# A change to a kernel

A Trainium2 kernel in raw Bass. Each change is traced through the code before it is run; then its result is given, and at the end why.

## The inputs

From the reference program:

~~~python
kernel_name = 'mk_xattn_ffn_d1_seqx_r2_7a6f9c'
~~~

The reference program's inputs, by name, type and shape:

~~~text
x: float32 [8, 1024, 512]
ctx_2048: float32 [8, 1601, 1024]
mask_BxS2_if0: int32 [8, 1601]
L0_xattn_W_in: float32 [512, 512]
L0_xattn_b_in: float32 [512]
L0_xattn_g_res: float32 [512]
L0_xattn_g_init: float32 [1024]
L0_ffn_Wq: float32 [512, 512]
L0_ffn_Wk: float32 [512, 512]
L0_ffn_Wv: float32 [512, 512]
L0_ffn_Wqa: float32 [512, 64]
L0_ffn_Wqb: float32 [64, 512]
L0_ffn_Wka: float32 [512, 64]
L0_ffn_Wkb: float32 [64, 512]
L0_ffn_Wg1a: float32 [512, 16]
L0_ffn_Wg1b: float32 [16, 512]
L0_ffn_bg1: float32 [512]
L0_ffn_Wg2a: float32 [512, 16]
L0_ffn_Wg2b: float32 [16, 512]
L0_ffn_bg2: float32 [512]
L0_ffn_We: float32 [512, 4]
L0_ffn_Wga: float32 [512, 64]
L0_ffn_Wgb: float32 [64, 512]
L0_ffn_norm_w: float32 [64]
L0_ffn_Wo: float32 [512, 512]
~~~

## The kernel

This version passes the check below. Parts that the changes do not touch are left out, as marked.

~~~python
import math
from contextlib import ExitStack
import concourse.bass as bass
from concourse import mybir
ALU = mybir.AluOpType
ACT = mybir.ActivationFunctionType
AX = mybir.AxisListType
F32 = mybir.dt.float32
BF16 = mybir.dt.bfloat16
I32 = mybir.dt.int32
F32R = mybir.dt.float32r
LOOP_FROM, UNROLL = 4, 2
P = 128
D = 512
KC = D // P
H, DK = 8, 64
PAIRS = H // 2
NE = 4
SLOTS = 1 + NE
LORA, GLR = 64, 16
LN_EPS = 1e-5
RMS_EPS = 1e-5
NORMALIZER = 16.0
SCALE = DK ** -0.5
LOGP = -0.001
B_COEF = math.exp(LOGP)
WEIGHTS = 2 + 3 * KC
SELECTED = 12
SMALL = 5 + 5 + 5 + 2
LN_A = math.log(-math.expm1(LOGP))
def xattn_ffn(nc, x, ctx_in, lens, w_in, b_in, g_res, g_init, wq, wk, wv, wqa, wqb, wka, wkb,
              wg1a, wg1b, bg1, wg2a, wg2b, bg2, we, wga, wgb, norm_w, wo, out):
    B, S, _ = x.shape
    PLEN, DG = ctx_in.shape[1], ctx_in.shape[2]
    TB = S // P
    NT = B * TB
    LC = -(-PLEN // P)
    LCF = PLEN // P
    TAIL = PLEN - LCF * P
    NCOL = B * LC
# ... lines 41 to 44 left out
    with stack:
        def sb(name, shape, dt=F32):
            return stack.enter_context(nc.sbuf_tensor(name, shape, dt))
        def sem(name):
            return stack.enter_context(nc.semaphore(name))
        bank = [stack.enter_context(nc.psum_tensor(f"bank{i}", [P, D], F32)) for i in range(8)]
# ... lines 51 to 62 left out
        keep = sb("keep", [P, NT + UNROLL])
        wq_hi, wk_hi, wv_hi, w_in_hi = (sb(n, [P, KC, D], F32R) for n in ("wq_hi", "wk_hi", "wv_hi", "w_in_hi"))
        wq_lo, wk_lo, wv_lo, w_in_lo = (sb(n, [P, KC, D], F32R) for n in ("wq_lo", "wk_lo", "wv_lo", "w_in_lo"))
        wo_s = sb("wo_s", [P, KC, D])
        low_hi, low_lo = (sb(n, [P, KC, 2 * P + NE], F32R) for n in ("low_hi", "low_lo"))
        we_s = sb("we_s", [P, KC, NE])
        w_up_hi, w_up_lo = (sb(n, [P, 2, D], F32R) for n in ("w_up_hi", "w_up_lo"))
        g_res_s = sb("g_res_s", [P, KC])
        b_in_s = sb("b_in_s", [P, D])
        g_init_s = sb("g_init_s", [P, D])
# ... lines 73 to 88 left out
        rs2 = sb("rs2", [P, 2])
        xhat_hi = sb("xhat_hi", [P, KC, P], F32R)
        xhat_lo = sb("xhat_lo", [P, KC, P], F32R)
        tri_bound = sb("tri_bound", [P, P], BF16)
        dist = sb("dist", [P, P])
        decay_w = sb("decay_w", [P, P])
        dist_p = decay_w
        carry_y = sb("carry_y", [P, P])
        in_past = sb("in_past", [P, P])
        w_depool, w_carry = decay_w, carry_y
        depool = sb("depool", [P, 2, D])
        resid = sb("resid", [P, D])
        x1 = sb("x1", [P, D])
        xn_hi = sb("xn_hi", [P, KC, P], F32R)
        xn_lo = sb("xn_lo", [P, KC, P], F32R)
# ... lines 104 to 121 left out
        q1 = sb("q1", [P, D])
        k1 = sb("k1", [P, D])
        q2 = sb("q2", [P, D])
        v = sb("v", [P, 2, D])
        v_e = sb("v_e", [P, NE, D])
        gate_l = sb("gate_l", [P, 3, D])
        g_norm = sb("g_norm", [P, D])
# ... lines 129 to 131 left out
        k2_exp = sb("k2_exp", [P, D])
        k2_sum = sb("k2_sum", [P, H])
        k2_rec = sb("k2_rec", [P, H])
        k2_fac = sb("k2_fac", [P, H])
        e1p = sb("e1p", [P, D])
        e1m = sb("e1m", [P, D])
        e2p = sb("e2p", [P, D])
        e2m = sb("e2m", [P, D])
        dec = sb("dec", [P, 2, 2, PAIRS, SLOTS])
        dec_first = sb("dec_first", [P, 2, PAIRS, SLOTS])
        kt1 = sb("kt1", [P, 2, D])
        kt2 = sb("kt2", [P, D])
        q1_t = sb("q1_t", [P, PAIRS, P])
        k1_t = sb("k1_t", [P, PAIRS, P])
        q2_t = sb("q2_t", [P, PAIRS, P])
        k2_t = sb("k2_t", [P, PAIRS, P])
        att1 = sb("att1", [P, 2, PAIRS, P])
        att2 = sb("att2", [P, 2, PAIRS, P])
        state = sb("state", [P, PAIRS, SLOTS, DK])
# ... lines 151 to 153 left out
        o_rs = sb("o_rs", [P, H])
        o_n = sb("o_n", [P, D])
        o_sq = o_n
        o_t = sb("o_t", [P, KC, P])
        ctx_bin = o_n[:, :].bitcast(BF16)
        ones, mean_of, mean_of_q = mask2[:, 0, :], mask2[:, 1, :], cum_mat2[:, :]
        lens_rows = in_past[:, :].bitcast(I32)
# ... lines 161 to 168 left out
        ends = scratch[1][:, 1, 0:NCOL].rearrange("p (b c) -> p b c", b=B)
        wrapped = scratch[1][:, 2, 0:NCOL]
        hi_no = scratch[1][:, 3, 0:NCOL]
        w_stage = [[g_norm, q2, q1, k1], [x1, e1p, e1m, e2p], [o, resid, q1_t[:, :, :].rearrange("p a t -> p (a t)"), k2_exp]]
        w_low = kt1[:, :, :].rearrange("p a n -> p (a n)").rearrange("p (c n) -> p c n", c=KC)
        w_in_rows = ctx[:, :, :].rearrange("p a n -> p (a n)").rearrange("p (c n) -> p c n", c=KC)
        lo_no = scratch[2][:, 0, 0:NCOL]
# ... lines 176 to 178 left out
        before = scratch[3][:, 0, 0:NT].rearrange("p (b t) -> p b t", b=B)
# ... lines 180 to 214 left out
        res_out = [sem(f"res_out{j}") for j in range(2)]
        def moved(eng, semaphores, tile, par):
            if not isinstance(tile, int) or tile >= 0:
                eng.wait_ge(semaphores[par], (tile - par) * 8 + 16)
        def at(eng, semaphore, tile):
            if isinstance(tile, int):
                if tile < 0:
                    return
                tile = min(tile, NT - 1)
            eng.wait_ge(semaphore, tile + 1)
        def summed(eng, tile, parts=2 * NE + 1):
            eng.wait_ge(s["o_sum"], (2 * NE + 1) * tile + parts)
        def heads(a):
            return a.rearrange("p (h d) -> p h d", h=H)
        def over_heads(col):
            return col.unsqueeze(2).to_broadcast([P, H, DK])
        def run(eng, step):
            for i in range(LOOP_FROM):
                step(i, i % UNROLL)
            with eng.Fori(LOOP_FROM, NT, UNROLL) as i:
                for u in range(UNROLL):
                    step(i + u, u)
            for i in range(NT, NT + 2):
                step(i, i % UNROLL)
        def live(tile):
            return not isinstance(tile, int) or 0 <= tile < NT
        block = stack.enter_context(nc.Block())
        @block.sync
        def _(sp):
            sp.wait_ge(s["consts_made"], 1)
            for b in range(B):
                sp.dma_start(lens_i[b * LCF:(b + 1) * LCF, :],
                             lens[b, 0:LCF * P].rearrange("(c k) -> c k", k=P)).then_inc(s["lens_in"], 16)
            sp.dma_start(lens_i[B * LCF:NCOL, 0:TAIL], lens[:, LCF * P:PLEN]).then_inc(s["lens_in"], 16)
            for dst, src in ((w_in_rows, w_in), (wo_s, wo)):
                sp.dma_start(dst[:, :, :], src.rearrange("(c p) n -> p c n", p=P)).then_inc(s["weights_in"], 16)
            for stage, src in zip(w_stage, (wq, wk, wv)):
                for k in range(KC):
                    sp.dma_start(stage[k][:, :], src[k * P:(k + 1) * P, :]).then_inc(s["weights_in"], 16)
            def load_x(t, par):
                at(sp, s["resid_made"], t - 2)
                sp.dma_start(xs[:, par, :], x_rows[bass.ds(t * P, P), :]).then_inc(x_in[par], 16)
            def load_ctx(t, par):
                at(sp, s["dep_made"], t - 2)
                at(sp, s["ctx_sq"], t - 2)
                row = sp.value_load(first_row[0:1, bass.ds(t, 1)], min_val=0, max_val=B * PLEN - P)
                sp.dma_start(ctx[:, par, :], ctx_rows[bass.ds(row, P), :]).then_inc(ctx_loaded[par], 16)
            load_x(0, 0)
            sp.wait_ge(s["tables_ready"], 1)
            sp.wait_ge(s["w_in_turned"], 1)
            load_ctx(0, 0)
            def step(i, u):
                if not isinstance(i, int) or i + 1 < NT:
                    load_ctx(i + 1, 1 - u)
                    load_x(i + 1, 1 - u)
                if live(i - 2):
                    at(sp, s["res_made"], i - 2)
                    sp.dma_start(out_rows[bass.ds((i - 2) * P, P), :], x1_late[:, u, :]).then_inc(res_out[u], 16)
            for i in range(LOOP_FROM):
                step(i, i % 2)
            with sp.Fori(LOOP_FROM, NT - 2, 2) as i:
                for u in range(2):
                    step(i + u, u)
            for i in range(NT - 2, NT + 2):
                step(i, i % 2)
            for par in range(2):
                moved(sp, res_out, NT - 2 + par, par)
        @block.gpsimd
        def _(pool):
# ... lines 284 to 296 left out
            g.memset(keep[:, :], 1.0)
            g.memset(w_low[:, :, :], 0.0)
            g.memset(state[:, :, :, :], 0.0)
            g.memset(depool[:, 1, :], 0.0)
            g.iota(row_no[:, :], pattern=[[0, 1]], base=1, channel_multiplier=1,
                   allow_small_or_imprecise_dtypes=True)
            g.iota(rank[:, :], pattern=[[-1, NE]], base=NE, channel_multiplier=0,
# ... lines 304 to 308 left out
            g.iota(row_start, pattern=[[PLEN, B], [0, TB]], base=0, channel_multiplier=0,
                   allow_small_or_imprecise_dtypes=True).then_inc(s["consts_made"], 1)
            pool.wait_ge(s["consts_made"], 1)
            done = 0
            def then(ins):
                nonlocal done
                done += 1
                ins.then_inc(s["consts_selected"], 1)
                pool.wait_ge(s["consts_selected"], done)
# ... lines 318 to 337 left out
            def step(i, u):
# ... lines 339 to 352 left out
                if live(a):
# ... lines 354 to 356 left out
                    moved(pool, res_out, b - 2, pb)
                    g.tensor_tensor(xs[:, pa, :], xs[:, pa, :], b_in_s[:, :], ALU.add).then_inc(s["xb_made"], 1)
                if live(c):
                    at(pool, s["sig_made"], c)
                    at(pool, s["g_normed"], c)
                    at(pool, s["o_gated_made"], c - 1)
                    g.tensor_tensor(g_silu[:, :], g_norm[:, :], sig, ALU.mult).then_inc(s["silu_made"], 1)
                if live(c):
                    for j, one, two in ((0, s["a1e_masked"], s["a2e_masked"]), (1, s["a1o_masked"], s["a2o_masked"])):
# ... lines 366 to 369 left out
                if live(b):
                    if not live(a):
                        at(pool, s["x1_made"], b)
                        moved(pool, res_out, b - 2, pb)
                    g.tensor_copy(x1_late[:, pb, :], x1[:, :]).then_inc(s["x1_moved"], 1)
                if live(c):
                    at(pool, s["o_sq_made"], c)
# ... lines 377 to 380 left out
                if live(b):
# ... lines 382 to 384 left out
                    at(pool, s["k1_turned"], b - 1)
                    g.tensor_tensor(kt1[:, pb, :], k1[:, :], e1m[:, :], ALU.mult).then_inc(s["kt1_made"], 1)
                    at(pool, s["gt2_exped"], b)
                    at(pool, s["k2_exped"], b)
                    at(pool, s["kt2_made"], b - 1)
                    g.tensor_tensor(e2m[:, :], k2_exp[:, :], e2m[:, :], ALU.mult).then_inc(s["k2d_made"], 1)
                if live(a):
                    at(pool, s["dep_copied"], a)
                    at(pool, s["x1_made"], a - 1)
                    g.tensor_tensor(resid[:, :], depool[:, pa, :], g_init_s[:, :], ALU.mult).then_inc(s["dep_scaled"], 1)
                    at(pool, s["dep_scaled"], a)
                    at(pool, s["xb_made"], a)
                    g.tensor_tensor(resid[:, :], resid[:, :], xs[:, pa, :], ALU.add).then_inc(s["resid_made"], 1)
                    at(pool, s["x1_var"], a)
                    g.tensor_tensor(rs2[:, pa:pa + 1], var2[:, :], minus_half[:, 0:1], ALU.pow).then_inc(s["x1_rs"], 1)
                if live(c):
                    at(pool, s["state_added"], c)
# ... lines 402 to 406 left out
        def _(act):
            sc = nc.scalar
            sc.preload_act_table_set("natural_log_exp_and_others")
            sc.dma_start(g_res_s[:, :], g_res.rearrange("(c p) -> p c", p=P),
                         allow_slow_non_contiguous=True).then_inc(s["small_in"], 16)
            sc.dma_start(b_in_s[:, :], b_in.unsqueeze(0).to_broadcast([P, D])).then_inc(s["small_in"], 16)
            sc.dma_start(g_init_s[:, :], g_init[0:D].unsqueeze(0).to_broadcast([P, D])).then_inc(s["small_in"], 16)
            sc.dma_start(norm_s[:, :], norm_w.unsqueeze(0).to_broadcast([P, DK])).then_inc(s["small_in"], 16)
            sc.dma_start(we_s[:, :, :], we.rearrange("(c p) n -> p c n", p=P)).then_inc(s["small_in"], 16)
            act.wait_ge(s["consts_made"], 1)
            for c0, w, src in ((0, LORA, wqa), (LORA, LORA, wka), (P, LORA, wga), (P + 64, GLR, wg1a),
                               (P + 96, GLR, wg2a)):
                sc.dma_start(w_low[:, :, c0:c0 + w], src.rearrange("(c p) n -> p c n", p=P)).then_inc(s["small_in"], 16)
            for r0, h, src in ((0, 0, wqb), (64, 0, wkb), (0, 1, wgb), (64, 1, wg1b), (96, 1, wg2b)):
                sc.dma_start(w_up_rows[r0:r0 + src.shape[0], h, :], src).then_inc(s["small_in"], 16)
            for r0, src in ((64 + GLR, bg1), (96 + GLR, bg2)):
                sc.dma_start(w_up_rows[r0:r0 + 1, 1, :], src.unsqueeze(0)).then_inc(s["small_in"], 16)
            act.wait_ge(s["small_in"], 16 * SMALL)
            sc.copy(w_up_hi[:, :, :], w_up_rows[:, :, :]).then_inc(s["weights_rounded"], 1)
            for n, (stage, hi) in enumerate(zip(w_stage, (wq_hi, wk_hi, wv_hi))):
                for k in range(KC):
                    act.wait_ge(s["centred"], n * KC + k + 1)
                    sc.copy(hi[:, k, :], stage[k][:, :]).then_inc(s["weights_rounded"], 1)
            act.wait_ge(s["centred"], 3 * KC + 1)
            sc.copy(low_hi[:, :, 0:2 * P], w_low)
            sc.copy(low_hi[:, :, 2 * P:2 * P + NE], we_s[:, :, :]).then_inc(s["weights_rounded"], 1)
            def step(i, u):
                a, b, c = i, i - 1, i - 2
                pa, pb, pc = u, 1 - u, u
                if live(a):
                    moved(act, ctx_loaded, a, pa)
                    at(act, s["ctx_var"], a - 1)
                    at(act, s["o_turned"], a - 3)
                    sc.activation(ctx_bin, ctx[:, pa, :], ACT.Square, accum_out=ctx_ss[:, :]).then_inc(s["ctx_sq"], 1)
                if live(b):
                    at(act, s["l_sub_made"], b)
# ... lines 443 to 452 left out
                if live(a):
                    at(act, s["xhat_turned"], a)
                    at(act, s["w_made"], a - 1)
                    sc.copy(xhat_hi[:, :, :], bank[0][:, :].rearrange("p (c t) -> p c t", c=KC)).then_inc(s["xhat_t_made"], 1)
                    at(act, s["dist_pos"], a)
                    at(act, s["dep_made"], a - 1)
                    sc.activation(decay_w[:, :], dist_p[:, :], ACT.Exp, scale=LN_A).then_inc(s["decay_made"], 1)
                    sc.activation(carry_y[96:P, :], dist[96:P, :], ACT.Exp, scale=LN_A,
                                  bias=carry_bias[96:P, :]).then_inc(s["carry_made"], 1)
                if live(b):
                    at(act, s["q1_made"], b)
                    at(act, s["qt1_made"], b - 1)
                    sc.mul(q1[:, :], bank[7][:, :], rs2[:, pb:pb + 1]).then_inc(s["q1_copied"], 1)
                    at(act, z_min[2], b)
                    sc.activation(gate_l[:, 2, :], gate_l[:, 2, :], ACT.Exp).then_inc(z_exp[2], 1)
                    at(act, z_exp[2], b)
# ... lines 469 to 471 left out
                    at(act, s["qt2_made"], b - 1)
                    sc.mul(q2[:, :], bank[4][:, :], fac_q[:, 0:1]).then_inc(s["q2_copied"], 1)
                    at(act, s["k1_made"], b)
                    at(act, s["kt1_made"], b - 1)
                    sc.mul(k1[:, :], bank[3][:, :], rs2[:, pb:pb + 1]).then_inc(s["k1_copied"], 1)
                    at(act, z_min[0], b)
                    sc.activation(gate_l[:, 0, :], gate_l[:, 0, :], ACT.Exp).then_inc(z_exp[0], 1)
                    at(act, z_exp[0], b)
# ... lines 480 to 484 left out
                    at(act, s["k2_subbed"], b)
                    sc.activation(k2_exp[:, :], k2_exp[:, :], ACT.Exp).then_inc(s["k2_exped"], 1)
                    at(act, l_made[2], b)
                    at(act, s["silu_made"], b - 1)
                    sc.activation(sig, gate_l[:, 2, :], ACT.Exp, scale=-1.0).then_inc(s["sig_made"], 1)
                if live(b):
                    at(act, s["gt1_made"], b)
                    at(act, s["q1_turned"], b - 1)
                    at(act, s["kt1_made"], b - 1)
                    sc.activation(e1p[:, :], bank[0][:, :], ACT.Exp)
                    sc.activation(e1m[:, :], bank[0][:, :], ACT.Exp, scale=-1.0).then_inc(s["gt1_exped"], 1)
                    at(act, s["gt2_made"], b)
                    at(act, s["q2_turned"], b - 1)
# ... lines 498 to 503 left out
                    sc.activation(o_sq[:, :], o[:, :], ACT.Square).then_inc(s["o_sq_made"], 1)
                if live(a):
                    at(act, s["dep_made"], a)
                    at(act, s["dep_scaled"], a - 2)
                    sc.copy(depool[:, pa, :], bank[5][:, :]).then_inc(s["dep_copied"], 1)
                if live(b):
                    at(act, s["v_made"], b)
                    at(act, s["kvd_made"], b - 2)
# ... lines 512 to 523 left out
                    for j in range(2):
                        last = sc.activation(dv[:, :, j, 1:SLOTS],
                                      bank[2][:, 8:8 + 2 * PAIRS * NE].rearrange("p (a j s) -> p a j s", a=PAIRS, j=2)[:, :, j, :],
                                      ACT.Exp)
                    last.then_inc(s["dec_exped"], 1)
                if live(c):
                    at(act, s["o_turned"], c)
                    at(act, s["y_made"], c - 1)
                    sc.copy(o_t[:, :, :], bank[4][:, :].rearrange("p (c t) -> p c t", c=KC)).then_inc(s["o_t_made"], 1)
                if live(b):
                    at(act, s["q1_turned"], b)
                    at(act, s["o_made"], b - 1)
                    sc.copy(q1_t[:, :, :], bank[3][:, :].rearrange("p (a t) -> p a t", a=PAIRS)).then_inc(s["q1_t_made"], 1)
                    at(act, s["k1_turned"], b)
                    sc.copy(k1_t[:, :, :], bank[6][:, :].rearrange("p (a t) -> p a t", a=PAIRS)).then_inc(s["k1_t_made"], 1)
                if live(b):
                    at(act, s["q2_turned"], b)
                    sc.copy(q2_t[:, :, :], bank[5][:, :].rearrange("p (a t) -> p a t", a=PAIRS)).then_inc(s["q2_t_made"], 1)
                if live(a):
                    at(act, s["xn_turned"], a)
                    at(act, s["v_made"], a - 1)
                    turned = bank[1][:, :].rearrange("p (c t) -> p c t", c=KC)
                    sc.copy(xn_hi[:, :, :], turned).then_inc(s["xn_hi_made"], 1)
                if live(b):
                    at(act, s["k2_turned"], b)
                    sc.copy(k2_t[:, :, :], bank[0][:, :].rearrange("p (a t) -> p a t", a=PAIRS)).then_inc(s["k2_t_made"], 1)
            run(act, step)
        @block.tensor
        def _(pe):
# ... lines 553 to 558 left out
            mm(bank[1][:, 0:NCOL], triu[:, :], lens_t, start=True, stop=True)
            mm(bank[2][:, 0:NCOL], ones, lens_t, start=True, stop=True).then_inc(s["lens_summed"], 1)
            for b in range(B):
                pe.wait_ge(s["hot_ready"], b + 1)
# ... lines 563 to 566 left out
            pe.wait_ge(s["counts_ready"], 1)
            mm(bank[4][:, 0:NT], ones, bound[:, 0:NT], start=True, stop=True).then_inc(s["totals_ready"], 1)
            pe.wait_ge(s["weights_in"], 16 * WEIGHTS)
            for n, (stage, mean) in enumerate(zip(w_stage, (mean_of_q, mean_of, mean_of))):
                for k in range(KC):
# ... lines 572 to 589 left out
            def rows(j):
                return slice(DK * j, DK * j + DK)
            def turn(bk, src):
                for k in range(KC):
                    last = te.transpose(bank[bk][:, k * P:(k + 1) * P], src[:, k * P:(k + 1) * P], ident[:, :])
                return last
            def product(bk, lhs_t, w):
                for k in range(KC):
                    last = mm(bank[bk][:, :], lhs_t[:, k, :], w[:, k, :], start=(k == 0), stop=(k == KC - 1))
                return last
            def times(dst, x_hi, x_lo, w_hi, w_lo, k):
                mm(dst, x_hi[:, k, :], w_hi[:, k, :], start=(k == 0), stop=False)
                mm(dst, x_hi[:, k, :], w_lo[:, k, :], start=False, stop=False)
                return mm(dst, x_lo[:, k, :], w_hi[:, k, :], start=False, stop=(k == KC - 1))
            def step(i, u):
                a, b, c = i, i - 1, i - 2
                pa, pb, pc = u, 1 - u, u
                def attention(kt, qt, bk, pr):
                    for j in range(2):
                        last = mm(bank[bk + j][:, pr * P:(pr + 1) * P], kt[rows(j), pr, :], qt[rows(j), pr, :],
                                  start=True, stop=True)
                    return last
                if live(c):
                    at(pe, s["q1_t_made"], c)
                    at(pe, s["k1_t_made"], c)
                    for pr in range(PAIRS):
                        last = attention(k1_t, q1_t, 3, pr)
                    last.then_inc(s["a1_made"], 1)
                if live(b):
                    at(pe, s["xn_lo_made"], b)
# ... lines 620 to 623 left out
                if live(c):
                    at(pe, s["q2_t_made"], c)
                    at(pe, s["k2_t_made"], c)
                    at(pe, s["o_t_made"], c - 1)
                    for pr in range(PAIRS):
                        last = attention(k2_t, q2_t, 5, pr)
                    last.then_inc(s["a2_made"], 1)
                if live(b):
                    at(pe, s["low_out"], b)
# ... lines 633 to 636 left out
                if live(a):
                    moved(pe, x_in, a, pa)
                    at(pe, s["k2_t_made"], a - 2)
                    turn(0, xs[:, pa]).then_inc(s["xhat_turned"], 1)
                    at(pe, s["tri_made"], a)
                    at(pe, s["xn_lo_made"], a - 1)
                    mm(bank[1][:, 0:P], ones_b[:, :], tri_bound[:, :], start=True, stop=True).then_inc(s["cum_made"], 1)
                if live(b):
                    at(pe, s["x1_made"], b)
# ... lines 646 to 648 left out
                def head_cols(pr, j):
                    return slice((2 * pr + j) * DK, (2 * pr + j + 1) * DK)
                def dense(j):
                    for pr in range(PAIRS):
                        last = mm(bank[6][:, head_cols(pr, j)], q1_t[rows(j), pr, :], state[rows(j), pr, 0, :],
                                  start=(j == 0 and pr == 0), stop=(j == 1), skip_group_check=True)
                    return last
                def own(pr, j):
                    mm(bank[6][:, head_cols(pr, j)], att1[:, j, pr, :], v[:, pc, head_cols(pr, j)],
                       start=False, stop=(j == 0), skip_group_check=True)
                def routed(half, banks):
                    for pr in (2 * half, 2 * half + 1):
                        for j in range(2):
                            last = mm(bank[banks[j]][:, (pr % 2) * NE * DK:(pr % 2 + 1) * NE * DK], q2_t[rows(j), pr, :],
                                      state[rows(j), pr, 1:SLOTS, :], start=True, stop=True)
                    return last
                def up(half, parts):
                    for n, (x_part, w_part) in enumerate(((up_hi, w_up_hi), (up_hi, w_up_lo), (up_lo, w_up_hi))):
                        for bk, at_row, height in parts:
                            last = mm(bank[bk][:, :], x_part[at_row:at_row + height, half * P:(half + 1) * P],
                                      w_part[at_row:at_row + height, half, :], start=(n == 0), stop=(n == 2))
                    return last
# ... lines 671 to 677 left out
                def keys_and_own(k):
                    if live(b):
                        last = times(bank[3][:, :], xn_hi, xn_lo, wk_hi, wk_lo, k)
                        if k == KC - 1:
                            last.then_inc(s["k1_made"], 1)
                    if live(c):
                        if k % 2 == 0:
                            pe.wait_ge(s["att_summed"], 2 * c + 1 + k // 2)
                        own(2 * (k % 2), k // 2)
                        own(2 * (k % 2) + 1, k // 2)
# ... lines 688 to 713 left out
                if live(b):
                    at(pe, l_made[0], b)
                    mm(bank[0][:, :], cum_mat[:, :], gate_l[:, 0, :], start=True, stop=True).then_inc(s["gt1_made"], 1)
                if live(c):
                    at(pe, s["q2_copied"], c + 1)
                    at(pe, s["k2_subbed"], c + 1)
                    routed(1, (4, 5)).then_inc(s["o_made"], 1)
                if live(b):
                    at(pe, l_made[1], b)
                    mm(bank[1][:, :], cum_mat2[:, :], gate_l[:, 1, :], start=True, stop=True).then_inc(s["gt2_made"], 1)
                if live(b):
                    if live(c):
# ... lines 726 to 741 left out
                if live(a):
                    at(pe, s["dep_w_made"], a)
                    at(pe, s["dep_copied"], a - 1)
                    mm(bank[5][:, :], w_depool[:, :], ctx[:, pa, 0:D], start=True, stop=False)
                    mm(bank[5][:, :], w_carry[96:P, :], depool[96:P, 1 - pa, :], start=False, stop=True,
                       tile_position=(96, 0)).then_inc(s["dep_made"], 1)
                if live(c):
                    for bk, prs, made in ((4, (0, 1), s["kv0_made"]), (5, (2, 3), s["kv1_made"])):
# ... lines 750 to 761 left out
                for k in range(KC):
                    if k == KC - 1 and live(c):
                        at(pe, s["o_n_made"], c)
                        at(pe, s["kv0_added"], c)
                        turn(4, o_n).then_inc(s["o_turned"], 1)
                    if live(a):
                        last = times(bank[7][:, :], xhat_hi, xhat_lo, w_in_hi, w_in_lo, k)
                        if k == KC - 1:
                            last.then_inc(s["w_made"], 1)
                    if live(c):
                        for j in range(2):
# ... lines 773 to 776 left out
                if live(b):
                    at(pe, s["qt1_made"], b)
                    at(pe, s["v_copied"], b)
                    turn(3, e1p).then_inc(s["q1_turned"], 1)
                    at(pe, s["kt1_made"], b)
                    at(pe, s["state_added"], b - 1)
                    turn(6, kt1[:, pb]).then_inc(s["k1_turned"], 1)
                if live(b):
                    at(pe, s["qt2_made"], b)
                    at(pe, s["dep_copied"], b + 1)
                    at(pe, s["kv1_added"], b - 1)
                    turn(5, e2p).then_inc(s["q2_turned"], 1)
                if live(c):
                    at(pe, s["o_t_made"], c)
                    at(pe, s["dec_exped"], c + 1)
                    product(2, o_t, wo_s).then_inc(s["y_made"], 1)
                if live(a):
                    at(pe, s["x1_made"], a)
                    at(pe, s["gt2_exped"], a - 1)
                    turn(1, x1).then_inc(s["xn_turned"], 1)
                if live(b):
                    at(pe, s["kt2_made"], b)
                    at(pe, s["gt1_exped"], b)
                    turn(0, kt2).then_inc(s["k2_turned"], 1)
            run(pe, step)
        @block.vector
        def _(dve):
            ve = nc.vector
            n = 0
            def then(ins):
                nonlocal n
                n += 1
                ins.then_inc(s["prologue_step"], 1)
                dve.wait_ge(s["prologue_step"], n)
# ... lines 811 to 816 left out
            def by_batch(ap):
                return ap[:, 0:B * LCF].rearrange("p (b c) -> p b c", b=B), ap[:, B * LCF:NCOL].unsqueeze(2)
# ... lines 819 to 854 left out
            for k in range(KC):
                ve.scalar_tensor_tensor(w_stage[0][k][:, :], w_stage[0][k][:, :], SCALE, bank[0][:, :], ALU.mult,
                                        ALU.subtract).then_inc(s["centred"], 1)
            for w in (1, 2):
                dve.wait_ge(s["means_made"], w + 1)
                for k in range(KC):
                    ve.tensor_tensor(w_stage[w][k][:, :], w_stage[w][k][:, :], bank[w][:, :],
                                     ALU.subtract).then_inc(s["centred"], 1)
            dve.wait_ge(s["means_made"], 4)
            ve.tensor_tensor(w_low, w_low, bank[3][:, 0:2 * P].unsqueeze(1).to_broadcast([P, KC, 2 * P]), ALU.subtract)
            ve.tensor_tensor(we_s[:, :, :], we_s[:, :, :],
                             bank[3][:, 2 * P:2 * P + NE].unsqueeze(1).to_broadcast([P, KC, NE]),
                             ALU.subtract).then_inc(s["centred"], 1)
            for w, (stage, hi, lo) in enumerate(zip(w_stage, (wq_hi, wk_hi, wv_hi), (wq_lo, wk_lo, wv_lo))):
                for k in range(KC):
                    dve.wait_ge(s["weights_rounded"], w * KC + k + 2)
                    ve.tensor_tensor(lo[:, k, :], stage[k][:, :], hi[:, k, :].bitcast(F32), ALU.subtract)
            ve.tensor_tensor(w_up_lo[:, :, :], w_up_rows[:, :, :], w_up_hi[:, :, :].bitcast(F32), ALU.subtract)
            dve.wait_ge(s["weights_rounded"], 3 * KC + 2)
            ve.tensor_tensor(low_lo[:, :, 0:2 * P], w_low, low_hi[:, :, 0:2 * P].bitcast(F32), ALU.subtract)
            then(ve.tensor_tensor(low_lo[:, :, 2 * P:2 * P + NE], we_s[:, :, :],
                                  low_hi[:, :, 2 * P:2 * P + NE].bitcast(F32), ALU.subtract))
            dve.wait_ge(s["small_in"], 16 * SMALL)
            ve.tensor_scalar(g_init_s[:, :], g_init_s[:, :], B_COEF, None, ALU.mult)
            dve.wait_ge(s["w_in_turned"], 1)
            for k in range(KC):
# ... lines 881 to 893 left out
            def step(i, u):
                a, b, c = i, i - 1, i - 2
                pa, pb, pc = u, 1 - u, u
                if live(a):
                    moved(dve, x_in, a, pa)
                    ve.bn_stats(stat[:, :], xs[:, pa, :]).then_inc(s["x_stats"], 1)
                    at(dve, s["cum_made"], a - 1)
                    ve.tensor_scalar(tri_bound[:, :], triu_b[:, :], bound[:, bass.ds(a, 1)], None,
# ... lines 902 to 1055 left out
                    ve.tensor_tensor(e1p[:, :], q1[:, :], e1p[:, :], ALU.mult).then_inc(s["qt1_made"], 1)
# ... lines 1057 to 1085 left out
                if live(b):
# ... lines 1087 to 1092 left out
                    at(dve, s["kv1_made"], b - 1)
                    ve.tensor_tensor(heads(kt2[:, :]), heads(e2m[:, :]), over_heads(k2_fac[:, :]),
                                     ALU.mult).then_inc(s["kt2_made"], 1)
                if live(a):
                    at(dve, s["w_made"], a)
                    at(dve, s["resid_made"], a)
                    at(dve, s["x1_moved"], a - 1)
                    at(dve, s["xn_turned"], a - 1)
                    ve.scalar_tensor_tensor(x1[:, :], bank[7][:, :], rs_a[:, 0:1], resid[:, :], ALU.mult,
                                            ALU.add).then_inc(s["x1_made"], 1)
                    at(dve, s["x1_made"], a)
                    ve.bn_stats(stat2[:, :], x1[:, :]).then_inc(s["x1_stats"], 1)
                    at(dve, s["x1_stats"], a)
                    at(dve, s["x1_var"], a - 1)
                    ve.memset(idle[:, :], 0.0)
                    ve.bn_aggr(mv2[:, :], stat2[:, :]).then_inc(s["x1_mean"], 1)
                    at(dve, s["x1_mean"], a)
                    at(dve, s["x1_rs"], a - 1)
                    ve.tensor_scalar(var2[:, :], mv2[:, 1:2], LN_EPS, None, ALU.add).then_inc(s["x1_var"], 1)
                if live(c):
                    at(dve, s["y_made"], c)
                    at(dve, s["x1_moved"], c)
                    ve.tensor_tensor(x1_late[:, pc, :], bank[2][:, :], x1_late[:, pc, :], ALU.add).then_inc(s["res_made"], 1)
                if live(a):
                    at(dve, s["xn_hi_made"], a)
                    ve.tensor_tensor(xn_lo[:, :, :], bank[1][:, :].rearrange("p (c t) -> p c t", c=KC),
                                     xn_hi[:, :, :].bitcast(F32), ALU.subtract).then_inc(s["xn_lo_made"], 1)
            run(dve, step)
_INS = ['x', 'ctx_2048', 'mask_BxS2_if0', 'L0_xattn_W_in', 'L0_xattn_b_in', 'L0_xattn_g_res', 'L0_xattn_g_init',
        'L0_ffn_Wq', 'L0_ffn_Wk', 'L0_ffn_Wv', 'L0_ffn_Wqa', 'L0_ffn_Wqb', 'L0_ffn_Wka', 'L0_ffn_Wkb',
        'L0_ffn_Wg1a', 'L0_ffn_Wg1b', 'L0_ffn_bg1', 'L0_ffn_Wg2a', 'L0_ffn_Wg2b', 'L0_ffn_bg2', 'L0_ffn_We',
        'L0_ffn_Wga', 'L0_ffn_Wgb', 'L0_ffn_norm_w', 'L0_ffn_Wo']
def kernel(**inputs):
# ... lines 1126 to 1130 left out
    for name in _INS:
        a = np.ascontiguousarray(inputs[name])
        arrays[f"in_{name}"] = a
        args.append(nc.dram_tensor(f"in_{name}", a.shape, mybir.dt.from_np(a.dtype), kind="ExternalInput").ap())
    out = nc.dram_tensor("out", inputs["x"].shape, F32, kind="ExternalOutput").ap()
# ... lines 1136 to 1139 left out
~~~

## The check

Each version is built for the chip and then run in the instruction-level simulator with its race detector on. The run must end, and the outputs must be finite and agree with the reference within bounds. A version can fail by a data race, a semaphore race, a deadlock, NaN or inf, wrong values, a read of memory that it has not written, or a refusal by the build. The simulator fills memory that was never written with NaN and refuses most reads of bytes that still belong to an earlier tile. The race detector takes semaphore waits and drains, with what follows from them, as order. Queue order serves between TensorE's matmuls and transposes, except in the row-tile case below; on another engine it does not order a compute instruction's write after an earlier compute instruction's read, whatever the distance. It also counts as data races, when nothing orders them, two engines on one PSUM bank and 32-partition quadrant, reads included; two matmuls from different row tiles of one tiling mode into one bank and quadrant; and two Pool instructions in which different Q7 cores both read or both write the same 16 partitions, the cores being counted from each operand's start partition. A wait on an engine's compute instruction covers its earlier compute instructions. Most reads of SBUF or PSUM bytes last written under another tensor's name are refused, padding included.

## Change 1, to the kernel above

~~~diff
--- before.py
+++ after.py
@@ -24,7 +24,7 @@
 SCALE = DK ** -0.5
 LOGP = -0.001
 B_COEF = math.exp(LOGP)
-WEIGHTS = 2 + 3 * KC
+WEIGHTS = 1 + 3 * KC
 SELECTED = 12
 SMALL = 5 + 5 + 5 + 2
 LN_A = math.log(-math.expm1(LOGP))
@@ -63,7 +63,7 @@
         keep = sb("keep", [P, NT + UNROLL])
         wq_hi, wk_hi, wv_hi, w_in_hi = (sb(n, [P, KC, D], F32R) for n in ("wq_hi", "wk_hi", "wv_hi", "w_in_hi"))
         wq_lo, wk_lo, wv_lo, w_in_lo = (sb(n, [P, KC, D], F32R) for n in ("wq_lo", "wk_lo", "wv_lo", "w_in_lo"))
-        wo_s = sb("wo_s", [P, KC, D])
+        wo_hi, wo_lo = (sb(n, [P, KC, D], F32R) for n in ("wo_hi", "wo_lo"))
         low_hi, low_lo = (sb(n, [P, KC, 2 * P + NE], F32R) for n in ("low_hi", "low_lo"))
         we_s = sb("we_s", [P, KC, NE])
         w_up_hi, w_up_lo = (sb(n, [P, 2, D], F32R) for n in ("w_up_hi", "w_up_lo"))
@@ -89,6 +89,7 @@
         rs2 = sb("rs2", [P, 2])
         xhat_hi = sb("xhat_hi", [P, KC, P], F32R)
         xhat_lo = sb("xhat_lo", [P, KC, P], F32R)
+        o_t_hi, o_t_lo = xhat_hi, xhat_lo
         tri_bound = sb("tri_bound", [P, P], BF16)
         dist = sb("dist", [P, P])
         decay_w = sb("decay_w", [P, P])
@@ -96,8 +97,7 @@
         carry_y = sb("carry_y", [P, P])
         in_past = sb("in_past", [P, P])
         w_depool, w_carry = decay_w, carry_y
-        depool = sb("depool", [P, 2, D])
-        resid = sb("resid", [P, D])
+        depool = sb("depool", [P, D])
         x1 = sb("x1", [P, D])
         xn_hi = sb("xn_hi", [P, KC, P], F32R)
         xn_lo = sb("xn_lo", [P, KC, P], F32R)
@@ -135,6 +135,7 @@
         k2_fac = sb("k2_fac", [P, H])
         e1p = sb("e1p", [P, D])
         e1m = sb("e1m", [P, D])
+        resid = e1m
         e2p = sb("e2p", [P, D])
         e2m = sb("e2m", [P, D])
         dec = sb("dec", [P, 2, 2, PAIRS, SLOTS])
@@ -142,9 +143,9 @@
         kt1 = sb("kt1", [P, 2, D])
         kt2 = sb("kt2", [P, D])
         q1_t = sb("q1_t", [P, PAIRS, P])
-        k1_t = sb("k1_t", [P, PAIRS, P])
+        k1_t = q1[:, :].rearrange("p (a t) -> p a t", a=PAIRS)
         q2_t = sb("q2_t", [P, PAIRS, P])
-        k2_t = sb("k2_t", [P, PAIRS, P])
+        k2_t = k1[:, :].rearrange("p (a t) -> p a t", a=PAIRS)
         att1 = sb("att1", [P, 2, PAIRS, P])
         att2 = sb("att2", [P, 2, PAIRS, P])
         state = sb("state", [P, PAIRS, SLOTS, DK])
@@ -154,7 +155,6 @@
         o_rs = sb("o_rs", [P, H])
         o_n = sb("o_n", [P, D])
         o_sq = o_n
-        o_t = sb("o_t", [P, KC, P])
         ctx_bin = o_n[:, :].bitcast(BF16)
         ones, mean_of, mean_of_q = mask2[:, 0, :], mask2[:, 1, :], cum_mat2[:, :]
         lens_rows = in_past[:, :].bitcast(I32)
@@ -169,7 +169,7 @@
         ends = scratch[1][:, 1, 0:NCOL].rearrange("p (b c) -> p b c", b=B)
         wrapped = scratch[1][:, 2, 0:NCOL]
         hi_no = scratch[1][:, 3, 0:NCOL]
-        w_stage = [[g_norm, q2, q1, k1], [x1, e1p, e1m, e2p], [o, resid, q1_t[:, :, :].rearrange("p a t -> p (a t)"), k2_exp]]
+        w_stage = [[g_norm, q2, q1, k1], [x1, e1p, e1m, e2p], [o, kt2, q1_t[:, :, :].rearrange("p a t -> p (a t)"), k2_exp]]
         w_low = kt1[:, :, :].rearrange("p a n -> p (a n)").rearrange("p (c n) -> p c n", c=KC)
         w_in_rows = ctx[:, :, :].rearrange("p a n -> p (a n)").rearrange("p (c n) -> p c n", c=KC)
         lo_no = scratch[2][:, 0, 0:NCOL]
@@ -224,6 +224,8 @@
             eng.wait_ge(semaphore, tile + 1)
         def summed(eng, tile, parts=2 * NE + 1):
             eng.wait_ge(s["o_sum"], (2 * NE + 1) * tile + parts)
+        def split(eng, tile, parts):
+            eng.wait_ge(s["o_t_made"], 2 * tile + parts)
         def heads(a):
             return a.rearrange("p (h d) -> p h d", h=H)
         def over_heads(col):
@@ -246,8 +248,7 @@
                 sp.dma_start(lens_i[b * LCF:(b + 1) * LCF, :],
                              lens[b, 0:LCF * P].rearrange("(c k) -> c k", k=P)).then_inc(s["lens_in"], 16)
             sp.dma_start(lens_i[B * LCF:NCOL, 0:TAIL], lens[:, LCF * P:PLEN]).then_inc(s["lens_in"], 16)
-            for dst, src in ((w_in_rows, w_in), (wo_s, wo)):
-                sp.dma_start(dst[:, :, :], src.rearrange("(c p) n -> p c n", p=P)).then_inc(s["weights_in"], 16)
+            sp.dma_start(w_in_rows, w_in.rearrange("(c p) n -> p c n", p=P)).then_inc(s["weights_in"], 16)
             for stage, src in zip(w_stage, (wq, wk, wv)):
                 for k in range(KC):
                     sp.dma_start(stage[k][:, :], src[k * P:(k + 1) * P, :]).then_inc(s["weights_in"], 16)
@@ -261,6 +262,7 @@
                 sp.dma_start(ctx[:, par, :], ctx_rows[bass.ds(row, P), :]).then_inc(ctx_loaded[par], 16)
             load_x(0, 0)
             sp.wait_ge(s["tables_ready"], 1)
+            sp.dma_start(v_e[:, :, :], wo.rearrange("(c p) n -> p c n", p=P)).then_inc(s["weights_in"], 16)
             sp.wait_ge(s["w_in_turned"], 1)
             load_ctx(0, 0)
             def step(i, u):
@@ -297,7 +299,7 @@
             g.memset(keep[:, :], 1.0)
             g.memset(w_low[:, :, :], 0.0)
             g.memset(state[:, :, :, :], 0.0)
-            g.memset(depool[:, 1, :], 0.0)
+            g.memset(depool[:, :], 0.0)
             g.iota(row_no[:, :], pattern=[[0, 1]], base=1, channel_multiplier=1,
                    allow_small_or_imprecise_dtypes=True)
             g.iota(rank[:, :], pattern=[[-1, NE]], base=NE, channel_multiplier=0,
@@ -391,7 +393,8 @@
                 if live(a):
                     at(pool, s["dep_copied"], a)
                     at(pool, s["x1_made"], a - 1)
-                    g.tensor_tensor(resid[:, :], depool[:, pa, :], g_init_s[:, :], ALU.mult).then_inc(s["dep_scaled"], 1)
+                    at(pool, s["kt1_made"], a - 1)
+                    g.tensor_tensor(resid[:, :], depool[:, :], g_init_s[:, :], ALU.mult).then_inc(s["dep_scaled"], 1)
                     at(pool, s["dep_scaled"], a)
                     at(pool, s["xb_made"], a)
                     g.tensor_tensor(resid[:, :], resid[:, :], xs[:, pa, :], ALU.add).then_inc(s["resid_made"], 1)
@@ -430,6 +433,8 @@
             act.wait_ge(s["centred"], 3 * KC + 1)
             sc.copy(low_hi[:, :, 0:2 * P], w_low)
             sc.copy(low_hi[:, :, 2 * P:2 * P + NE], we_s[:, :, :]).then_inc(s["weights_rounded"], 1)
+            act.wait_ge(s["weights_in"], 16 * (WEIGHTS + 1))
+            sc.copy(wo_hi[:, :, :], v_e[:, :, :]).then_inc(s["weights_rounded"], 1)
             def step(i, u):
                 a, b, c = i, i - 1, i - 2
                 pa, pb, pc = u, 1 - u, u
@@ -453,6 +458,7 @@
                 if live(a):
                     at(act, s["xhat_turned"], a)
                     at(act, s["w_made"], a - 1)
+                    at(act, s["y_made"], a - 3)
                     sc.copy(xhat_hi[:, :, :], bank[0][:, :].rearrange("p (c t) -> p c t", c=KC)).then_inc(s["xhat_t_made"], 1)
                     at(act, s["dist_pos"], a)
                     at(act, s["dep_made"], a - 1)
@@ -462,6 +468,7 @@
                 if live(b):
                     at(act, s["q1_made"], b)
                     at(act, s["qt1_made"], b - 1)
+                    at(act, s["a1_made"], b - 1)
                     sc.mul(q1[:, :], bank[7][:, :], rs2[:, pb:pb + 1]).then_inc(s["q1_copied"], 1)
                     at(act, z_min[2], b)
                     sc.activation(gate_l[:, 2, :], gate_l[:, 2, :], ACT.Exp).then_inc(z_exp[2], 1)
@@ -473,6 +480,7 @@
                     sc.mul(q2[:, :], bank[4][:, :], fac_q[:, 0:1]).then_inc(s["q2_copied"], 1)
                     at(act, s["k1_made"], b)
                     at(act, s["kt1_made"], b - 1)
+                    at(act, s["a2_made"], b - 1)
                     sc.mul(k1[:, :], bank[3][:, :], rs2[:, pb:pb + 1]).then_inc(s["k1_copied"], 1)
                     at(act, z_min[0], b)
                     sc.activation(gate_l[:, 0, :], gate_l[:, 0, :], ACT.Exp).then_inc(z_exp[0], 1)
@@ -491,6 +499,7 @@
                     at(act, s["gt1_made"], b)
                     at(act, s["q1_turned"], b - 1)
                     at(act, s["kt1_made"], b - 1)
+                    at(act, s["x1_made"], b)
                     sc.activation(e1p[:, :], bank[0][:, :], ACT.Exp)
                     sc.activation(e1m[:, :], bank[0][:, :], ACT.Exp, scale=-1.0).then_inc(s["gt1_exped"], 1)
                     at(act, s["gt2_made"], b)
@@ -504,8 +513,8 @@
                     sc.activation(o_sq[:, :], o[:, :], ACT.Square).then_inc(s["o_sq_made"], 1)
                 if live(a):
                     at(act, s["dep_made"], a)
-                    at(act, s["dep_scaled"], a - 2)
-                    sc.copy(depool[:, pa, :], bank[5][:, :]).then_inc(s["dep_copied"], 1)
+                    at(act, s["dep_scaled"], a - 1)
+                    sc.copy(depool[:, :], bank[5][:, :]).then_inc(s["dep_copied"], 1)
                 if live(b):
                     at(act, s["v_made"], b)
                     at(act, s["kvd_made"], b - 2)
@@ -528,25 +537,27 @@
                     last.then_inc(s["dec_exped"], 1)
                 if live(c):
                     at(act, s["o_turned"], c)
-                    at(act, s["y_made"], c - 1)
-                    sc.copy(o_t[:, :, :], bank[4][:, :].rearrange("p (c t) -> p c t", c=KC)).then_inc(s["o_t_made"], 1)
+                    at(act, s["w_made"], a)
+                    sc.copy(o_t_hi[:, :, :], bank[4][:, :].rearrange("p (c t) -> p c t", c=KC)).then_inc(s["o_t_made"], 1)
                 if live(b):
                     at(act, s["q1_turned"], b)
                     at(act, s["o_made"], b - 1)
                     sc.copy(q1_t[:, :, :], bank[3][:, :].rearrange("p (a t) -> p a t", a=PAIRS)).then_inc(s["q1_t_made"], 1)
                     at(act, s["k1_turned"], b)
-                    sc.copy(k1_t[:, :, :], bank[6][:, :].rearrange("p (a t) -> p a t", a=PAIRS)).then_inc(s["k1_t_made"], 1)
+                    at(act, s["qt1_made"], b)
+                    sc.copy(k1_t, bank[6][:, :].rearrange("p (a t) -> p a t", a=PAIRS)).then_inc(s["k1_t_made"], 1)
                 if live(b):
                     at(act, s["q2_turned"], b)
                     sc.copy(q2_t[:, :, :], bank[5][:, :].rearrange("p (a t) -> p a t", a=PAIRS)).then_inc(s["q2_t_made"], 1)
+                if live(b):
+                    at(act, s["k2_turned"], b)
+                    at(act, s["kt1_made"], b)
+                    sc.copy(k2_t, bank[0][:, :].rearrange("p (a t) -> p a t", a=PAIRS)).then_inc(s["k2_t_made"], 1)
                 if live(a):
                     at(act, s["xn_turned"], a)
                     at(act, s["v_made"], a - 1)
                     turned = bank[1][:, :].rearrange("p (c t) -> p c t", c=KC)
                     sc.copy(xn_hi[:, :, :], turned).then_inc(s["xn_hi_made"], 1)
-                if live(b):
-                    at(act, s["k2_turned"], b)
-                    sc.copy(k2_t[:, :, :], bank[0][:, :].rearrange("p (a t) -> p a t", a=PAIRS)).then_inc(s["k2_t_made"], 1)
             run(act, step)
         @block.tensor
         def _(pe):
@@ -593,10 +604,6 @@
                 for k in range(KC):
                     last = te.transpose(bank[bk][:, k * P:(k + 1) * P], src[:, k * P:(k + 1) * P], ident[:, :])
                 return last
-            def product(bk, lhs_t, w):
-                for k in range(KC):
-                    last = mm(bank[bk][:, :], lhs_t[:, k, :], w[:, k, :], start=(k == 0), stop=(k == KC - 1))
-                return last
             def times(dst, x_hi, x_lo, w_hi, w_lo, k):
                 mm(dst, x_hi[:, k, :], w_hi[:, k, :], start=(k == 0), stop=False)
                 mm(dst, x_hi[:, k, :], w_lo[:, k, :], start=False, stop=False)
@@ -624,7 +631,6 @@
                 if live(c):
                     at(pe, s["q2_t_made"], c)
                     at(pe, s["k2_t_made"], c)
-                    at(pe, s["o_t_made"], c - 1)
                     for pr in range(PAIRS):
                         last = attention(k2_t, q2_t, 5, pr)
                     last.then_inc(s["a2_made"], 1)
@@ -743,7 +749,7 @@
                     at(pe, s["dep_w_made"], a)
                     at(pe, s["dep_copied"], a - 1)
                     mm(bank[5][:, :], w_depool[:, :], ctx[:, pa, 0:D], start=True, stop=False)
-                    mm(bank[5][:, :], w_carry[96:P, :], depool[96:P, 1 - pa, :], start=False, stop=True,
+                    mm(bank[5][:, :], w_carry[96:P, :], depool[96:P, :], start=False, stop=True,
                        tile_position=(96, 0)).then_inc(s["dep_made"], 1)
                 if live(c):
                     for bk, prs, made in ((4, (0, 1), s["kv0_made"]), (5, (2, 3), s["kv1_made"])):
@@ -786,18 +792,20 @@
                     at(pe, s["dep_copied"], b + 1)
                     at(pe, s["kv1_added"], b - 1)
                     turn(5, e2p).then_inc(s["q2_turned"], 1)
-                if live(c):
-                    at(pe, s["o_t_made"], c)
-                    at(pe, s["dec_exped"], c + 1)
-                    product(2, o_t, wo_s).then_inc(s["y_made"], 1)
+                if live(b):
+                    at(pe, s["kt2_made"], b)
+                    at(pe, s["gt1_exped"], b)
+                    turn(0, kt2).then_inc(s["k2_turned"], 1)
                 if live(a):
                     at(pe, s["x1_made"], a)
                     at(pe, s["gt2_exped"], a - 1)
                     turn(1, x1).then_inc(s["xn_turned"], 1)
-                if live(b):
-                    at(pe, s["kt2_made"], b)
-                    at(pe, s["gt1_exped"], b)
-                    turn(0, kt2).then_inc(s["k2_turned"], 1)
+                if live(c):
+                    split(pe, c, 2)
+                    at(pe, s["dec_exped"], c + 1)
+                    for k in range(KC):
+                        last = times(bank[2][:, :], o_t_hi, o_t_lo, wo_hi, wo_lo, k)
+                    last.then_inc(s["y_made"], 1)
             run(pe, step)
         @block.vector
         def _(dve):
@@ -874,6 +882,8 @@
             ve.tensor_tensor(low_lo[:, :, 0:2 * P], w_low, low_hi[:, :, 0:2 * P].bitcast(F32), ALU.subtract)
             then(ve.tensor_tensor(low_lo[:, :, 2 * P:2 * P + NE], we_s[:, :, :],
                                   low_hi[:, :, 2 * P:2 * P + NE].bitcast(F32), ALU.subtract))
+            dve.wait_ge(s["weights_rounded"], 3 * KC + 3)
+            then(ve.tensor_tensor(wo_lo[:, :, :], v_e[:, :, :], wo_hi[:, :, :].bitcast(F32), ALU.subtract))
             dve.wait_ge(s["small_in"], 16 * SMALL)
             ve.tensor_scalar(g_init_s[:, :], g_init_s[:, :], B_COEF, None, ALU.mult)
             dve.wait_ge(s["w_in_turned"], 1)
@@ -1093,6 +1103,10 @@
                     at(dve, s["kv1_made"], b - 1)
                     ve.tensor_tensor(heads(kt2[:, :]), heads(e2m[:, :]), over_heads(k2_fac[:, :]),
                                      ALU.mult).then_inc(s["kt2_made"], 1)
+                if live(c):
+                    split(dve, c, 1)
+                    ve.tensor_tensor(o_t_lo[:, :, :], bank[4][:, :].rearrange("p (c t) -> p c t", c=KC),
+                                     o_t_hi[:, :, :].bitcast(F32), ALU.subtract).then_inc(s["o_t_made"], 1)
                 if live(a):
                     at(dve, s["w_made"], a)
                     at(dve, s["resid_made"], a)
@@ -1109,14 +1123,14 @@
                     at(dve, s["x1_mean"], a)
                     at(dve, s["x1_rs"], a - 1)
                     ve.tensor_scalar(var2[:, :], mv2[:, 1:2], LN_EPS, None, ALU.add).then_inc(s["x1_var"], 1)
+                if live(a):
+                    at(dve, s["xn_hi_made"], a)
+                    ve.tensor_tensor(xn_lo[:, :, :], bank[1][:, :].rearrange("p (c t) -> p c t", c=KC),
+                                     xn_hi[:, :, :].bitcast(F32), ALU.subtract).then_inc(s["xn_lo_made"], 1)
                 if live(c):
                     at(dve, s["y_made"], c)
                     at(dve, s["x1_moved"], c)
                     ve.tensor_tensor(x1_late[:, pc, :], bank[2][:, :], x1_late[:, pc, :], ALU.add).then_inc(s["res_made"], 1)
-                if live(a):
-                    at(dve, s["xn_hi_made"], a)
-                    ve.tensor_tensor(xn_lo[:, :, :], bank[1][:, :].rearrange("p (c t) -> p c t", c=KC),
-                                     xn_hi[:, :, :].bitcast(F32), ALU.subtract).then_inc(s["xn_lo_made"], 1)
             run(dve, step)
 _INS = ['x', 'ctx_2048', 'mask_BxS2_if0', 'L0_xattn_W_in', 'L0_xattn_b_in', 'L0_xattn_g_res', 'L0_xattn_g_init',
         'L0_ffn_Wq', 'L0_ffn_Wk', 'L0_ffn_Wv', 'L0_ffn_Wqa', 'L0_ffn_Wqb', 'L0_ffn_Wka', 'L0_ffn_Wkb',
~~~

### Trace

1. The hunks in order.
 - `WEIGHTS` goes from 14 to 13. `wo_s` gives way to `wo_hi`/`wo_lo`. `o_t_hi, o_t_lo = xhat_hi, xhat_lo`.
 - `depool` becomes single, `resid = e1m`, `k1_t` views `q1`, `k2_t` views `k1`, `o_t` is removed, `w_stage[2][1]` becomes `kt2`.
 - `split` waits on `o_t_made` at `2*tile+parts`.
 - SP loads `wo` into `v_e` after `tables_ready`.
 - Pool: the memset covers the single `depool`; a wait on `kt1_made` a-1 precedes the `resid` write.
 - ACT: `wo_hi` copy; waits on `y_made` a-3, `a1_made`, `a2_made`, `x1_made`, `dep_scaled` a-1, `w_made` a, `qt1_made`, `kt1_made`; the `k2_t` copy moves ahead of `xn_hi`.
 - PE: the `o_t_made` c-1 wait leaves; `turn(0, kt2)` moves up, the output product moves last and is split.
 - DVE: `wo_lo`, `o_t_lo`, and `xn_lo` ahead of `res_made`.

2. Weight counts. Before `tables_ready` SP issues 1 + 12 = 13 DMAs, so PE's `16 * WEIGHTS` = 208 is met by exactly these. The `wo` load is the fourteenth; ACT waits for 16*14 = 224. Could the fourteenth fill PE's 208 early? It is issued after `tables_ready`, whose producer is left out. If that came before the 13 loads land, increments could mix: 208 might be met with part of `wo` and an unfinished stage load. SP issues `wo` after a wait that concerns lens tables only, as its name says. Does `tables_ready` follow `weights_in`? The printed PE order puts `counts_ready` and `totals_ready` before `wait_ge(weights_in)`; the tables are likely derived from `totals_ready`, on PE before the weights wait. Then nothing printed orders the 13 landings before the issue of `wo`, and the wait at 208 can be met by different increments.

3. Testing that further. `tables_ready` is set by a DVE or Pool instruction in left-out lines (811 to 854, or 318 to 337). DVE's printed centring, which waits on `means_made`, comes after lines 819 to 854, so an increment there precedes centring unless a left-out line waits on `weights_in`. `w_stage[0][0]` and its neighbours are DMA targets and scratch uses `scratch[1..3]`, whose definition is left out. In the passing code the loads after `tables_ready` use `ctx_loaded`, a separate semaphore, so the question never arose there. The Trainium skill's DMA page says two in-flight DMAs sharing a semaphore can fill a count before the earlier has landed. Whether it is live depends on the unseen producer of `tables_ready`; PE's threshold of 208 with 224 possible is the open question.

4. `v_e` as staging. Nothing printed writes `v_e` before the loop, though lines 161 to 179 may alias scratch onto it; the load after `tables_ready` suggests exactly that: `scratch` may lie in `v_e`, released when the tables are ready. ACT reads at 224, DVE reads after `weights_rounded` 3*4+3 = 15. The count: `w_up_hi` 1, twelve stages 13, low 14, `wo_hi` 15. DVE's own wait at 14 matches `3 * KC + 2`. The DVE read of `v_e` rests on the ACT increment, which follows the DMA wait. The first loop write of `v_e` is by ACT or DVE in left-out lines; on DVE `then(...)` waits for completion, and ACT writes tile 0 after PE work that itself depends on DVE loop instructions.

5. `xhat_hi`/`o_t_hi` in turn. At step i=2 (a=2, c=0) ACT writes `xhat_hi` after `xhat_turned` 2 and `y_made` a-3 = -1, skipped. PE's `w_made` 2 reads it. ACT then writes `o_t_hi` for c=0 after `w_made` a; DVE `split(0,1)` waits for 1, writes `o_t_lo`, making 2; PE `split(0,2)` and `y_made` 1. At i=3 ACT waits `y_made` 0, i.e. 1. DVE's `xhat_lo` write follows ACT's `xhat_t_made`, ordered transitively. DVE's `o_t_lo` follows ACT's `w_made` wait, so PE's reads of `xhat_lo` are done. In the epilogue a = NT is clamped to NT-1, also valid. `o_t_made` alternates: ACT's tile c+1 increment follows PE's `y_made` c via `xhat_hi` while a is live. At c = NT-1, i = NT+1, the `y_made` wait in the live(a) block is absent; ACT's `o_turned` NT-1 comes from PE after its `y_made` NT-2 in queue order, and that product followed DVE's increment. Closed.

6. `bank[4]` under `o_t_lo`. DVE reads it after ACT. PE's next write to bank 4 follows the product in PE order, which waited for split 2. The removed `o_t_made` c-1 wait before `attention(k2_t, q2_t, 5, pr)` covers banks 5 and 6; bank 4 at the `a1` attention, banks 3 and 4, is reached only after the previous step's product. Both readers are done by then, and the removed wait is implied.

7. `resid = e1m`. Pool writes `resid` a after `kt1_made` a-1, the last reader of `e1m` for tile b = a-1. Pool itself emits `kt1_made` earlier in that step. DVE reads `resid` for `x1` a; ACT writes `e1m` for b at step b+1 after `x1_made` b. Is there a cycle? ACT at step i waits `x1_made` i-1, from step i-1. Pool's later `resid` a wait needs `kt1_made` i-1, in the same Pool block above. No loop. The name `e1m` is kept, so no other-name read.

8. `k1_t` on `q1`. ACT writes it after `qt1_made` b (DVE reads `q1`) and `k1_turned` b; PE reads at `a1_made` b in the next step. ACT's `q1` write for b+1 waits `a1_made` b. PE emits `a1_made` at the head of step i for c, needing only `q1_t_made` and `k1_t_made` of the previous step. `k2_t` on `k1`: `a2_made` b-1 = c is likewise early, ahead of the printed `k1_made`. Pool's `kt1` reads `k1`; ACT waits `kt1_made` b before the `k2_t` write. Closed.

9. `depool` single. PE's carry matmul at a reads `depool` of a-1 after `dep_copied` a-1; ACT overwrites after `dep_made` a and `dep_scaled` a-1. For a=0 the zeros come from the memset before `consts_made`. Pool's scale at a waits `dep_copied` a. Sound.

10. Reordered tail. PE: q2 turn, `k2_turned`, `xn_turned`, product. ACT: `o_t_hi`, `q1_t`, `k1_t`, `q2_t`, `k2_t`, `xn_hi`. DVE: `kt2`, `o_t_lo`, `x1`, `xn_lo`, `res_made`. `o_t_hi` needs `w_made` a, all early on PE. `turn(1, x1)` needs `x1`, after `o_t_lo`; that needs only ACT's `o_t_hi`. PE bank 0 for `turn(0, xs)` still waits `k2_t_made` a-2. No cycle. `kt2` as stage takes `wv` rows; it is overwritten by DVE in the loop after ACT's `weights_rounded` 15. The bank 2 product waits `dec_exped` as before.

11. Space falls: `wo_s`, half of `depool`, `resid`, `k1_t`, `k2_t`, `o_t` leave (8+2+2+2+2+2 KiB), 16 KiB enter. F32R operands match the existing `times` use.

12. Weighing. All loop hand-offs close. The one unclosed place is the shared `weights_in` semaphore: PE's 208 wait has a fourteenth increment whose issue is ordered only by `tables_ready`, and no printed line puts that behind the thirteen landings. That points to a semaphore race on the wait at `16 * WEIGHTS`, possible on every build if the tables do not depend on the weights, as the order of `totals_ready` before the weights wait suggests. The forecast leans to that over a pass.

Verdict before the run: it fails with a semaphore race (chance of passing: 40 in 100).

### Result

The version failed with a semaphore race.

~~~text
SemaphoreRace: SP (I-77) increments semaphore 102:weights_in from 208 to 224 and is not ordered after PE (I-1411)'s wait for it >= 208, which can be met by SP (I-62) (incremented it to 16), SP (I-63) (incremented it to 32), SP (I-64) (incremented it to 48), SP (I-65) (incremented it to 64), SP (I-66) (incremented it to 80), SP (I-67) (incremented it to 96), SP (I-68) (incremented it to 112), SP (I-69) (incremented it to 128), SP (I-70) (incremented it to 144), SP (I-71) (incremented it to 160), SP (I-72) (incremented it to 176), SP (I-73) (incremented it to 192), SP (I-74) (incremented it to 208) and also by SP (I-63) (incremented it to 32), SP (I-64) (incremented it to 48), SP (I-65) (incremented it to 64), SP (I-66) (incremented it to 80), SP (I-67) (incremented it to 96), SP (I-68) (incremented it to 112), SP (I-69) (incremented it to 128), SP (I-70) (incremented it to 144), SP (I-71)
~~~

## Trying a fix

Steps 2, 3 and 12 found this: I-77 is the `wo` load, the fourteenth increment (208 to 224); I-62 to I-74 are the thirteen that PE's I-1411 counts. The message is cut. SP must see 208 before issuing `wo`, which leaves both thresholds unchanged.

~~~diff
--- before.py
+++ after.py
@@ -263,4 +263,5 @@
             load_x(0, 0)
             sp.wait_ge(s["tables_ready"], 1)
+            sp.wait_ge(s["weights_in"], 16 * WEIGHTS)
             sp.dma_start(v_e[:, :, :], wo.rearrange("(c p) n -> p c n", p=P)).then_inc(s["weights_in"], 16)
             sp.wait_ge(s["w_in_turned"], 1)
~~~

The fourteenth increment is now ordered after the thirteen that make 208, so it cannot stand in for one of them. Those loads are already issued and need nothing later from SP, so no deadlock arises. No count or space total changes. The chief risk is a hidden race: DVE now emits `xn_lo_made` before `res_made`, and a left-out PE write to `bank[2]` may have rested on the old order. Chance of passing: 77 in 100.

The patched version passed the check.

The pass confirms that waiting for 208 before the `wo` load removes the race; the patched version was not run on a chip. The patch cures the fault and keeps the change. It gives up any overlap of `wo` with the thirteen loads. A semaphore of its own for `wo` would also serve. The `bank[2]` risk was a guess at left-out lines; no race was reported.

## Why change 1 failed

By the rule of the race check, where a wait counts DMA loads, as here, an increment that it does not count must be ordered after that wait or after the increments that it counted. Before the change all loads on `weights_in` counted towards the threshold of 224, and none came later. A chip could be harmed: by the Trainium skill's DMA page, one DMA's increments can fill the count for another not fully landed, so PE could read unlanded weights.

The trace in hindsight. The forecast of the trace was right. Steps 2 and 3 decided it. The part that rested on left-out lines, whether `tables_ready` orders the `wo` load, is settled by the message: it does not.

Step 3 is false in "the loads after `tables_ready` use `ctx_loaded`": the loop's `load_x` also follows and uses `x_in`. The conclusion stands, since neither is `weights_in`.

Step 4's aliasing of `scratch` onto `v_e`, and its first loop write, were guesses at left-out lines. The patched version keeps the loop hand-offs of steps 5 to 10 unchanged, and its pass closes them for the simulator only. No second fault showed.

To carry over. When a wait's threshold leaves out an increment of its semaphore, as here for a DMA load that moved later and kept its semaphore, check that this increment is ordered after that wait or after all the increments that the wait counts. Another semaphore's event serves only if it carries one of these two orders.
